# A change to a kernel

A Trainium2 kernel in Tile for eight cores. Each change is traced through the code before it is run; then its result is given, and at the end why.

## The inputs

From the reference program:

~~~python
kernel_name = 'mk_seq_postln_d1_jaxref_r4_b9ac87'
~~~

The reference program's inputs, by name, type and shape, before any split over the cores:

~~~text
L0_attn_x: bfloat16 [4, 1024, 256]
L0_attn_Wq: bfloat16 [256, 256]
L0_attn_Wk: bfloat16 [256, 256]
L0_attn_Wv: bfloat16 [256, 512]
L0_attn_Wg: bfloat16 [256, 512]
L0_attn_gk_w1: bfloat16 [256, 16]
L0_attn_gk_w2: bfloat16 [16, 256]
L0_attn_gk_b: bfloat16 [256]
L0_attn_Wo: bfloat16 [512, 256]
L0_attn_rms_w: bfloat16 [128]
L0_ffn_w1_w: bfloat16 [1024, 256]
L0_ffn_w1_s: bfloat16 [1024]
L0_ffn_w2_w: bfloat16 [1024, 256]
L0_ffn_w2_s: bfloat16 [1024]
L0_ffn_h1_w: bfloat16 [1024, 1024]
L0_ffn_h1_s: bfloat16 [1024]
L0_ffn_h2_w: bfloat16 [1024, 1024]
L0_ffn_h2_s: bfloat16 [1024]
L0_ffn_w3_w: bfloat16 [256, 1024]
L0_ffn_w3_s: bfloat16 [256]
~~~

## The kernel

This version passes the check below.

~~~python
import numpy as np
import ml_dtypes
import concourse.bass as bass
from concourse import mybir
BF = mybir.dt.bfloat16
F32 = mybir.dt.float32
I32 = mybir.dt.int32
ACT = mybir.ActivationFunctionType
ALU = mybir.AluOpType
LEVELS = (64, 32, 16, 8, 4, 2, 1)
FINE = (16, 8, 4, 2, 1)
FW = 16 * len(FINE) + 32
def input_shard_spec():
    return {"L0_attn_x": (("core_a", "core_b"), None, None)}
def _consts():
    s = np.arange(128)[:, None]
    t = np.arange(128)[None, :]
    cols = []
    for h in LEVELS:
        r = (t // (2 * h)) * 2 * h + h - 1
        left = (t % (2 * h)) < h
        cols.append(np.where(left, (s > t) & (s <= r), (s > r) & (s <= t)))
    cols.append(s <= t)
    emask = np.concatenate(cols, 1).astype(np.float32)
    strict = (s > t).astype(np.float32)
    ident = np.eye(128, dtype=np.float32)
    j = np.arange(128)[:, None] % 32
    fine = []
    for h in FINE:
        i = np.array([x for x in range(32) if (x % (2 * h)) >= h])[None, :]
        fine.append((i // (2 * h) == j // (2 * h)) & ((j % (2 * h)) < h))
    fine.append(np.arange(32)[None, :] == j)
    fine = np.concatenate(fine, 1).astype(np.float32)
    blk = ((s // 64) == (np.arange(256)[None, :] // 128)).astype(np.float32)
    ones = np.ones((128, 128), np.float32)
    small = np.concatenate([strict, ident, np.zeros((128, 128), np.float32), ident, ones, fine, blk], 1)
    return [c.astype(ml_dtypes.bfloat16) for c in (emask, small, ident)]
def kernel(tc, ins, outs):
    nc = tc.nc
    I = {k[3:]: v for k, v in ins.items()}
    out = outs[0]
    emask_np, small_np, ident_np = _consts()
    emask_d = nc.inline_tensor(emask_np, name="emask")
    ident_d = nc.inline_tensor(ident_np, name="ident")
    small_d = nc.inline_tensor(small_np, name="smallc")
    x = I["attn_x"]
    with (
        tc.sbuf_pool(name="keep", bufs=1) as keep,
        tc.sbuf_pool(name="work", bufs=2) as work,
        tc.psum_pool(name="psa", bufs=4) as psa,
        tc.psum_pool(name="psf", bufs=4) as psf,
    ):
        def K(shape, name, dt=BF):
            return keep.tile(shape, dt, name=name)
        def W(shape, tag, dt=BF, bufs=None):
            return work.tile(shape, dt, name=tag, tag=tag, bufs=bufs)
        def A(shape, dt=F32, nm="pa"):
            return psa.tile(shape, dt, name=nm, tag="pa")
        def F(shape, dt=F32, nm="pf"):
            return psf.tile(shape, dt, name=nm, tag="pf")
        def mm(o, l, r, start=True, stop=True):
            return nc.tensor.matmul(o, lhsT=l, rhs=r, start=start, stop=stop)
        V, S, G = nc.vector, nc.scalar, nc.gpsimd
        pid = nc.partition_id()
        half = pid % 2
        ident = K([128, 128], "ident")
        smallc = K([128, small_np.shape[1]], "smallc")
        emask = K([128, 1024], "emask")
        xloc = K([128, 4, 256], "xloc")
        xprev = K([128, 4, 256], "xprev")
        xpT = K([128, 2, 512], "xpT")
        xT = K([128, 2, 512], "xT")
        w1g = K([128, 2, 48], "w1g")
        w2g = K([65, 256], "w2g")
        wq = K([128, 2, 256], "wq")
        wk = K([128, 2, 256], "wk")
        wv = K([128, 2, 512], "wv")
        wg = K([128, 2, 512], "wg")
        wo = K([128, 4, 256], "wo")
        rmsw = K([128, 1], "rmsw")
        svec = K([32, 128], "svec")
        s3b = K([128, 256], "s3b")
        w1T = K([128, 2, 1024], "w1T")
        w2T = K([128, 2, 1024], "w2T")
        h1T = K([128, 8, 1024], "h1T")
        h2T = K([128, 8, 1024], "h2T")
        w3T = K([128, 8, 256], "w3T")
        def kpr(name):
            return I[name].rearrange("(k p) r -> p k r", p=128)
        w1r = K([128, 2, 16], "w1r")
        warm = K([128, 512], "warm")
        w2r = K([16, 256], "w2r")
        V.memset(warm[:], 0.0)
        S.dma_start(ident[:], ident_d[:, :])
        S.dma_start(w1r[:], kpr("attn_gk_w1"))
        S.dma_start(w2r[:], I["attn_gk_w2"][:, :])
        S.dma_start(w2g[64:65, :], I["attn_gk_b"][:].unsqueeze(0))
        table = K([128, 1], "table")
        S.activation(table[:], warm[:, 0:1], ACT.Softplus, scale=-1.0)
        nc.sync.dma_start(xloc[:], x[0, bass.ds(half * 512, 512), :].rearrange("(c p) d -> p c d", p=128))
        G.dma_start(xprev[:], x[0, 0:512, :].rearrange("(c p) d -> p c d", p=128))
        G.dma_start(wk[:], kpr("attn_Wk"))
        nc.sync.dma_start(wq[:], kpr("attn_Wq"))
        nc.sync.dma_start(emask[:], emask_d[:, :])
        G.dma_start(wv[:], kpr("attn_Wv"))
        nc.sync.dma_start(smallc[:], small_d[:, :])
        G.dma_start(wg[:], kpr("attn_Wg"))
        nc.sync.dma_start_transpose(w1T[:], I["ffn_w1_w"][:, :])
        nc.sync.dma_start_transpose(w2T[:], I["ffn_w2_w"][:, :])
        nc.sync.dma_start_transpose(h1T[:], I["ffn_h1_w"][:, :])
        nc.sync.dma_start_transpose(h2T[:], I["ffn_h2_w"][:, :])
        nc.sync.dma_start_transpose(w3T[:], I["ffn_w3_w"][:, :])
        V.memset(w1g[:], 0.0)
        V.memset(w2g[0:64, :], 0.0)
        V.tensor_copy(w1g[:, :, 0:16], w1r[:])
        V.tensor_copy(w1g[:, :, 32:48], w1r[:])
        V.tensor_copy(w2g[0:16, :], w2r[:])
        V.tensor_copy(w2g[32:48, :], w2r[:])
        wps = psa.tile([128, 512], F32, name="warm_ps", tag="pa")
        for _ in range(11):
            mm(wps[:], warm[:, 0:128], warm[:])
        strict = smallc[:, 0:128]
        identr = (smallc[:, 128:384], smallc[:, 256:512])
        ones = smallc[:, 512:640]
        fmask = smallc[:, 640:640 + FW]
        h1sb = {}
        for nm in ("l", "p"):
            h1sb[nm] = K([65, 512], "h1sb" + nm)
            V.memset(h1sb[nm][:], 0.0)
            V.memset(h1sb[nm][64:65, :], 1.0)
        flags = K([128, 2], "flags", F32)
        flag = K([128, 1], "flag", F32)
        V.memset(flags[:, 0:1], 0.0)
        V.memset(flags[:, 1:2], 1.0)
        AT = [K([128, 8, 128], f"AT{h}") for h in range(2)]
        for h in range(2):
            G.memset(AT[h][:], 0.0)
        def transposed(dst, src, hf, copy):
            tp = A([128, 2, 256], BF, nm="tp_transposed")
            for dt in range(2):
                for c2 in range(2):
                    nc.tensor.transpose(tp[:, dt, c2 * 128:(c2 + 1) * 128], src[:, hf * 2 + c2, dt * 128:(dt + 1) * 128], ident[:])
            copy(dst[:, :, hf * 256:hf * 256 + 256], tp[:])
        sp = {nm: K([128, 4, 256], "sp" + nm) for nm in ("l", "p")}
        def gates(nm, xt, hf):
            ts = slice(hf * 256, hf * 256 + 256)
            hp = A([48, 256], nm="hp_gates")
            for kt in range(2):
                mm(hp[:], w1g[:, kt, :], xt[:, kt, ts], kt == 0, kt == 1)
            hs = h1sb[nm]
            S.copy(hs[0:48, ts], hp[:])
            V.tensor_tensor(hs[32:48, ts], hp[32:48, :], hs[32:48, ts], ALU.subtract)
            gp = A([128, 2, 256], nm="gp_gates")
            for i in range(2):
                m = hf * 2 + i
                mm(gp[:, i, :], hs[:, m * 128:(m + 1) * 128], w2g[:])
            return S.activation(sp[nm][:, hf * 2:hf * 2 + 2, :], gp[:], ACT.Softplus, scale=-1.0)
        kd = {nm: K([128, 4, 256], "kd" + nm) for nm in ("l", "p")}
        qT = K([128, 2, 512], "qT")
        kT = K([128, 2, 512], "kT")
        vt = K([128, 4, 512], "vt")
        gt = K([128, 4, 512], "gt")
        E = K([128, 8, 2, 512], "E")
        X = K([128, 7, 2, 512], "X")
        qi = K([128, 2, 512], "qi")
        exps = []
        def exp(dst, src):
            with tc.issue_after(softplus_last):
                exps.append(S.activation(dst, src, ACT.Exp, scale=-1.0 / 16))
        def keys(nm, xt, hf):
            dp = F([128, 2, 256], nm="dp_keys")
            for i in range(2):
                m = hf * 2 + i
                later = range(m + 1, 4) if nm == "p" else ()
                mm(dp[:, i, :], strict, sp[nm][:, m, :], True, not len(later))
                for k in later:
                    mm(dp[:, i, :], ones, sp[nm][:, k, :], False, k == 3)
            ed = W([128, 2, 256], "ed")
            exp(ed[:], dp[:])
            kp = F([128, 2, 256], nm="kp_keys")
            for i in range(2):
                m = hf * 2 + i
                for kt in range(2):
                    mm(kp[:, i, :], xt[:, kt, m * 128:(m + 1) * 128], wk[:, kt, :], kt == 0, kt == 1)
            V.tensor_tensor(kd[nm][:, hf * 2:hf * 2 + 2, :], kp[:], ed[:], ALU.mult)
        def qk(hf, pool):
            ts = slice(hf * 256, hf * 256 + 256)
            for w, dst, sc in ((wk, kT, 1.0), (wq, qT, 0.125)):
                kp = pool([128, 2, 256], nm="kp_qk")
                for pr in range(2):
                    for kt in range(2):
                        mm(kp[:, pr, :], w[:, kt, pr * 128:(pr + 1) * 128], xT[:, kt, ts], kt == 0, kt == 1)
                S.activation(dst[:, :, ts], kp[:], ACT.Copy, scale=sc)
        def values(m):
            vp = F([128, 512], nm="vp_values")
            for kt in range(2):
                mm(vp[:], xT[:, kt, m * 128:(m + 1) * 128], wv[:, kt, :], kt == 0, kt == 1)
            S.copy(vt[:, m, :], vp[:])
        def zgate(h):
            zp = F([128, 512], nm="zp_zgate")
            for kt in range(2):
                mm(zp[:], wg[:, kt, h * 128:(h + 1) * 128], xT[:, kt, :], kt == 0, kt == 1)
            th = W([128, 512], "gth")
            with tc.issue_after(softplus_last):
                S.activation(th[:], zp[:], ACT.Tanh, scale=0.5)
            V.scalar_tensor_tensor(gt[:, h, :], th[:], 1.0, zp[:], ALU.add, ALU.mult)
        def decays(hf, pool):
            t0, t1 = hf * 256, hf * 256 + 256
            for g in range(2):
                for m in (2 * hf, 2 * hf + 1):
                    for pr in range(2):
                        ep = pool([128, 4, 128], nm="ep_decays")
                        mm(ep[:], sp["l"][:, m, pr * 128:(pr + 1) * 128], emask[:, g * 512:(g + 1) * 512])
                        exp(E[:, g * 4:g * 4 + 4, pr, m * 128:(m + 1) * 128], ep[:])
                for l in range(g * 4, min(g * 4 + 4, 7)):
                    h = LEVELS[l]
                    def v(t, a):
                        return t.rearrange("p r (n two h) -> p r n two h", two=2, h=h)[:, :, :, a, :]
                    for a, src in ((0, kT), (1, qT)):
                        V.tensor_tensor(v(X[:, l, :, t0:t1], a), v(src[:, :, t0:t1], a), v(E[:, l, :, t0:t1], a), ALU.mult)
            return V.tensor_tensor(qi[:, :, t0:t1], qT[:, :, t0:t1], E[:, 7, :, t0:t1], ALU.mult)
        st = [K([128, 2, 128], f"st{m}") for m in range(4)]
        def entering():
            V.tensor_copy(flag[:], flags[:, bass.ds(half, 1)])
            gT = K([128, 2, 256], "gT")
            gps = F([128, 2, 256], nm="gps_entering")
            for dt in range(2):
                for m in range(4):
                    mm(gps[:, dt, :], xprev[:, m, dt * 128:(dt + 1) * 128], kd["p"][:, m, :], m == 0, m == 3)
            S.copy(gT[:], gps[:])
            s0p = F([128, 2, 128], nm="s0p_entering")
            for hd in range(4):
                for dt in range(2):
                    mm(s0p[hd % 2 * 64:hd % 2 * 64 + 64, hd // 2, :], gT[:, dt, hd * 64:(hd + 1) * 64], wv[:, dt, hd * 128:(hd + 1) * 128], dt == 0, dt == 1)
            V.tensor_scalar(st[0][:], s0p[:], flag[:], None, ALU.mult)
        def states(m):
            up = F([128, 2, 128], nm="up_states")
            for hd in range(4):
                mm(up[hd % 2 * 64:hd % 2 * 64 + 64, hd // 2, :], kd["l"][:, m, hd * 64:(hd + 1) * 64], vt[:, m, hd * 128:(hd + 1) * 128])
            for pr in range(2):
                c = m * 128 + 127
                V.scalar_tensor_tensor(st[m + 1][:, pr, :], st[m][:, pr, :], E[:, 7, pr, c:c + 1], up[:, pr, :], ALU.mult, ALU.add)
        def scores(hf):
            at = AT[hf]
            fm = W([128, 8, FW], "fm")
            acc = fm[:, :, FW - 32:FW]
            for a in range(2):
                rows = slice(a * 64, a * 64 + 64)
                off = A([128, 4, 128], nm="off_scores")
                fine = A([128, 4, FW], nm="fine_scores")
                for c2 in range(2):
                    for pr in range(2):
                        ch = c2 * 2 + pr
                        t0 = hf * 256 + c2 * 128
                        mm(off[0:64, ch, 64:128], X[rows, 0, pr, t0:t0 + 64], X[rows, 0, pr, t0 + 64:t0 + 128])
                for c2 in range(2):
                    for pr in range(2):
                        ch = c2 * 2 + pr
                        for b in range(2):
                            t0 = hf * 256 + c2 * 128 + b * 64
                            mm(off[64 * b:64 * b + 32, ch, 64 * b + 32:64 * b + 64], X[rows, 1, pr, t0:t0 + 32], X[rows, 1, pr, t0 + 32:t0 + 64])
                for c2 in range(2):
                    for pr in range(2):
                        ch = c2 * 2 + pr
                        for li, h in enumerate(FINE):
                            for b in range(4):
                                t0 = hf * 256 + c2 * 128 + b * 32
                                xb = X[rows, li + 2, pr, t0:t0 + 32]
                                xr = xb.rearrange("p (n two h) -> p n two h", two=2, h=h)[:, :, 1, :]
                                mm(fine[32 * b:32 * b + 32, ch, li * 16:li * 16 + 16], xb, xr)
                        for b in range(4):
                            t0 = hf * 256 + c2 * 128 + b * 32
                            mm(fine[32 * b:32 * b + 32, ch, FW - 32:FW], kT[rows, pr, t0:t0 + 32], qT[rows, pr, t0:t0 + 32])
                ai = slice(a * 4, a * 4 + 4)
                V.tensor_tensor(fm[:, ai, :], fine[:], fmask.unsqueeze(1).to_broadcast([128, 4, FW]), ALU.mult)
                S.copy(at[0:64, ai, 64:128], off[0:64, :, 64:128])
                S.copy(at[0:32, ai, 32:64], off[0:32, :, 32:64])
                S.copy(at[64:96, ai, 96:128], off[64:96, :, 96:128])
            for li, h in enumerate(FINE):
                av = acc.rearrange("p c (n two h) -> p c n two h", two=2, h=h)[:, :, :, 1, :]
                fv = fm[:, :, li * 16:li * 16 + 16].rearrange("p c (n h) -> p c n h", h=h)
                V.tensor_tensor(av, av, fv, ALU.add)
            for b in range(4):
                (V.tensor_copy if b < 2 else S.copy)(at[32 * b:32 * b + 32, :, 32 * b:32 * b + 32], acc[32 * b:32 * b + 32, :, :])
        def rsqrt(xin, n, tag):
            y = W([128, n], tag + "y", F32)
            t = W([128, n], tag + "t", F32)
            V.tensor_scalar(y[:].bitcast(I32), xin.bitcast(I32), -0.5, 1597463007.0, ALU.mult, ALU.add)
            for _ in range(2):
                V.tensor_tensor(t[:], y[:], y[:], ALU.mult)
                V.scalar_tensor_tensor(t[:], t[:], -0.5, xin, ALU.mult, ALU.mult)
                V.scalar_tensor_tensor(y[:], t[:], 1.5, y[:], ALU.add, ALU.mult)
            return y
        def layernorm(yp, dst, tag):
            stt = W([128, 2, 6], tag + "st", F32)
            mv = W([128, 2, 2], tag + "mv", F32)
            ve = W([128, 2], tag + "ve", F32)
            for c2 in range(2):
                V.bn_stats(stt[:, c2, :], yp[:, c2, :])
                V.bn_aggr(mv[:, c2, :], stt[:, c2, :])
            V.tensor_scalar(ve[:], mv[:, :, 1], 1e-5, None, ALU.add)
            r = rsqrt(ve[:], 2, tag)
            for c2 in range(2):
                V.tensor_scalar(dst[:, c2, :], yp[:, c2, :], mv[:, c2, 0:1], r[:, c2:c2 + 1], ALU.subtract, ALU.mult)
        x1T = K([128, 2, 512], "x1T")
        def attn_out(hf):
            t0 = hf * 256
            og = W([128, 4, 256], "og")
            ogr = W([128, 4, 256], "ogr")
            msp = A([128, 8], nm="msp_attn_out")
            for a in range(2):
                rows = slice(a * 64, a * 64 + 64)
                op = A([128, 2, 256], nm="op_attn_out")
                for pr in range(2):
                    hd = pr * 2 + a
                    for c2 in range(2):
                        m = hf * 2 + c2
                        o = op[:, pr, c2 * 128:(c2 + 1) * 128]
                        mm(o, vt[:, m, hd * 128:(hd + 1) * 128], AT[hf][:, a * 4 + c2 * 2 + pr, :], True, False)
                        mm(o, st[m][rows, pr, :], qi[rows, pr, m * 128:(m + 1) * 128], False, True)
                sq = W([128, 2, 256], "sq")
                S.activation(sq[:], op[:], ACT.Square, scale=128 ** -0.5)
                V.tensor_tensor(ogr[:, a::2, :], op[:], gt[:, a::2, t0:t0 + 256], ALU.mult)
                for pr in range(2):
                    for c2 in range(2):
                        col = a * 4 + pr * 2 + c2
                        mm(msp[:, col:col + 1], sq[:, pr, c2 * 128:(c2 + 1) * 128], ones[:, 0:1])
            mse = W([128, 8], "mse", F32)
            V.tensor_scalar(mse[:], msp[:], 1e-5, None, ALU.add)
            r = rsqrt(mse[:], 8, "rms")
            rb16 = W([128, 8], "rb16")
            V.tensor_copy(rb16[:], r[:])
            for a in range(2):
                rb = A([128, 4, 128], nm="rb_attn_out")
                for k in range(4):
                    mm(rb[:, k, :], rb16[:, a * 4 + k:a * 4 + k + 1].to_broadcast([128, 128]), ident[:])
                V.tensor_tensor(og[:, a::2, :], ogr[:, a::2, :], rb[:].rearrange("p (r c) t -> p r (c t)", r=2), ALU.mult)
            yp = A([128, 2, 256], nm="yp_attn_out")
            for c2 in range(2):
                tt = t0 + c2 * 128
                for hd in range(4):
                    mm(yp[:, c2, :], og[:, hd, c2 * 128:(c2 + 1) * 128], wos[:, hd, :], hd == 0, False)
                for dt in range(2):
                    mm(yp[:, c2, :], xT[:, dt, tt:tt + 128], identr[dt], False, dt == 1)
            x1 = W([128, 2, 256], "x1")
            layernorm(yp, x1, "ln1")
            tp = A([128, 2, 256], BF, nm="tp_attn_out")
            for dt in range(2):
                for c2 in range(2):
                    nc.tensor.transpose(tp[:, dt, c2 * 128:(c2 + 1) * 128], x1[:, c2, dt * 128:(dt + 1) * 128], ident[:])
            V.tensor_copy(x1T[:, :, t0:t0 + 256], tp[:])
        hA = K([128, 8, 512], "hA")
        hB = K([128, 8, 512], "hB")
        hC = hA
        mine = [K([128, 2, 256], f"mine{h}") for h in range(2)]
        every = [K([128, 8, 512], f"every{h}") for h in range(2)]
        def ffn(hf):
            ts = slice(hf * 256, hf * 256 + 256)
            for ot in range(8):
                yp = F([128, 2, 256], nm="yp_ffn")
                for w, wT in enumerate((w1T, w2T)):
                    for kt in range(2):
                        mm(yp[:, w, :], wT[:, kt, ot * 128:(ot + 1) * 128], x1T[:, kt, ts], kt == 0, kt == 1)
                th = W([128, 256], "fth")
                S.activation(th[:], yp[:, 0, :], ACT.Tanh, scale=s1h[:, ot:ot + 1])
                aa = W([128, 256], "faa", F32)
                V.scalar_tensor_tensor(aa[:], th[:], 1.0, yp[:, 0, :], ALU.add, ALU.mult)
                V.scalar_tensor_tensor(hA[:, ot, ts], aa[:], s12[:, ot:ot + 1], yp[:, 1, :], ALU.mult, ALU.mult)
            for src, dst, wT, so in ((hA, hB, h1T, 16), (hB, hC, h2T, 24)):
                for ot in range(8):
                    yp = F([128, 256], nm="yp_ffn")
                    for kt in range(8):
                        mm(yp[:], wT[:, kt, ot * 128:(ot + 1) * 128], src[:, kt, ts], kt == 0, kt == 7)
                    with tc.issue_after(exps[-1].ins):
                        S.activation(dst[:, ot, ts], yp[:], ACT.Gelu, scale=sc[:, so + ot:so + ot + 1])
            zp = F([128, 2, 256], nm="zp_ffn")
            for c2 in range(2):
                tt = hf * 256 + c2 * 128
                for kt in range(8):
                    mm(zp[:, c2, :], hC[:, kt, tt:tt + 128], w3s[:, kt, :], kt == 0, False)
                for dt in range(2):
                    mm(zp[:, c2, :], x1T[:, dt, tt:tt + 128], identr[dt], False, dt == 1)
            layernorm(zp, mine[hf], "ln2")
        def give(hf):
            with tc.collective(replica_groups=[list(range(8))], shared_outs=[every[hf][:]], sems=1) as cc:
                (recv,) = cc.sems
                cc.remote_dma_broadcast_einops(every[hf][:], mine[hf][:].rearrange("p c d -> p (c d)"), remote_sem=recv, repeat="R p f -> S p R f")
                cc.wait_inc(recv, 16, acquire=[every[hf][:]])
            for r in range(8):
                t0 = (r % 2) * 512 + hf * 256
                nc.sync.dma_start(
                    out[r // 2, t0:t0 + 256, :].rearrange("(c p) d -> p c d", p=128),
                    every[hf][:, r, :].rearrange("p (c d) -> p c d", c=2),
                )
        transposed(xT, xloc, 0, V.tensor_copy)
        gates("l", xT, 0)
        transposed(xpT, xprev, 0, S.copy)
        transposed(xpT, xprev, 1, V.tensor_copy)
        transposed(xT, xloc, 1, S.copy)
        gates("p", xpT, 0)
        gates("p", xpT, 1)
        softplus_last = gates("l", xT, 1).ins
        qk(0, F)
        qi0 = decays(0, A).ins
        for h in range(4):
            zgate(h)
        scores(0)
        values(0)
        values(1)
        keys("p", xpT, 0)
        keys("p", xpT, 1)
        keys("l", xT, 0)
        entering()
        states(0)
        G.dma_start(wo[:], kpr("attn_Wo"))
        G.dma_start(rmsw[:], I["attn_rms_w"][:].unsqueeze(1))
        for i, n in enumerate(("w1_s", "w2_s", "h1_s", "h2_s")):
            G.dma_start(svec[i * 8:(i + 1) * 8, :], I["ffn_" + n].rearrange("(o p) -> o p", p=128))
        G.dma_start(s3b[:], I["ffn_w3_s"][:].unsqueeze(0).to_broadcast([128, 256]))
        wos = K([128, 4, 256], "wos")
        with tc.issue_after(qi0):
            V.tensor_scalar(wos[:], wo[:], rmsw[:], 0.5, ALU.mult, ALU.mult)
        attn_out(0)
        qk(1, F)
        decays(1, F)
        keys("l", xT, 1)
        states(1)
        values(2)
        states(2)
        values(3)
        scores(1)
        scp = F([128, 32], BF, nm="scp_give")
        nc.tensor.transpose(scp[:], svec[:], ident[0:32, 0:32])
        sc = K([128, 32], "sc", F32)
        V.tensor_copy(sc[:], scp[:])
        s1h = K([128, 8], "s1h", F32)
        s12 = K([128, 8], "s12", F32)
        V.tensor_scalar(s1h[:], sc[:, 0:8], 0.5, None, ALU.mult)
        V.tensor_tensor(s12[:], s1h[:], sc[:, 8:16], ALU.mult)
        w3s = K([128, 8, 256], "w3s")
        for k in range(8):
            G.tensor_tensor(w3s[:, k, :], w3T[:, k, :], s3b[:], ALU.mult)
        attn_out(1)
        ffn(0)
        give(0)
        ffn(1)
        give(1)
~~~

## The check

Each version is built for the chip and then run in the instruction-level simulator with its race detector on. The run must end, and the outputs must be finite and agree with the reference within bounds. A version can fail by a data race, a semaphore race, a deadlock, NaN or inf, wrong values, a read of memory that it has not written, or a refusal by the build. The simulator fills memory that was never written with NaN and refuses most reads of bytes that still belong to an earlier tile. Tile gives a tile its slot at its first write; tiles of one tag take their slots in the order in which the code first writes them, while other ready work may be reordered; a deadlock over slots is found when the kernel is built. The race detector takes semaphore waits and drains, with what follows from them, as order. Queue order serves between TensorE's matmuls and transposes, except in the row-tile case below; on another engine it does not order a compute instruction's write after an earlier compute instruction's read, whatever the distance. It also counts as data races, when nothing orders them, two engines on one PSUM bank and 32-partition quadrant, reads included; two matmuls from different row tiles of one tiling mode into one bank and quadrant; and two Pool instructions in which different Q7 cores both read or both write the same 16 partitions, the cores being counted from each operand's start partition. A wait on an engine's compute instruction covers its earlier compute instructions. Most reads of SBUF or PSUM bytes last written under another tensor's name are refused, padding included.

## Change 1, to the kernel above

~~~diff
--- before.py
+++ after.py
@@ -135,22 +135,22 @@
         AT = [K([128, 8, 128], f"AT{h}") for h in range(2)]
         for h in range(2):
             G.memset(AT[h][:], 0.0)
-        def transposed(dst, src, hf, copy):
-            tp = A([128, 2, 256], BF, nm="tp_transposed")
+        def transposed(dst, src, hf, copy, pool):
+            tp = pool([128, 2, 256], BF, nm="tp_transposed")
             for dt in range(2):
                 for c2 in range(2):
                     nc.tensor.transpose(tp[:, dt, c2 * 128:(c2 + 1) * 128], src[:, hf * 2 + c2, dt * 128:(dt + 1) * 128], ident[:])
             copy(dst[:, :, hf * 256:hf * 256 + 256], tp[:])
         sp = {nm: K([128, 4, 256], "sp" + nm) for nm in ("l", "p")}
-        def gates(nm, xt, hf):
+        def gates(nm, xt, hf, pool):
             ts = slice(hf * 256, hf * 256 + 256)
-            hp = A([48, 256], nm="hp_gates")
+            hp = pool([48, 256], nm="hp_gates")
             for kt in range(2):
                 mm(hp[:], w1g[:, kt, :], xt[:, kt, ts], kt == 0, kt == 1)
             hs = h1sb[nm]
             S.copy(hs[0:48, ts], hp[:])
             V.tensor_tensor(hs[32:48, ts], hp[32:48, :], hs[32:48, ts], ALU.subtract)
-            gp = A([128, 2, 256], nm="gp_gates")
+            gp = pool([128, 2, 256], nm="gp_gates")
             for i in range(2):
                 m = hf * 2 + i
                 mm(gp[:, i, :], hs[:, m * 128:(m + 1) * 128], w2g[:])
@@ -167,8 +167,18 @@
         def exp(dst, src):
             with tc.issue_after(softplus_last):
                 exps.append(S.activation(dst, src, ACT.Exp, scale=-1.0 / 16))
+        kk = {nm: K([128, 4, 256], "kk" + nm) for nm in ("l", "p")}
+        zs = K([128, 4, 512], "zs")
+        th = K([128, 4, 512], "th")
         def keys(nm, xt, hf):
-            dp = F([128, 2, 256], nm="dp_keys")
+            kp = F([128, 2, 256], nm="kp_keys")
+            for i in range(2):
+                m = hf * 2 + i
+                for kt in range(2):
+                    mm(kp[:, i, :], xt[:, kt, m * 128:(m + 1) * 128], wk[:, kt, :], kt == 0, kt == 1)
+            V.tensor_copy(kk[nm][:, hf * 2:hf * 2 + 2, :], kp[:])
+        def decayed(nm, hf):
+            dp = F([128, 2, 256], nm="dp_decayed")
             for i in range(2):
                 m = hf * 2 + i
                 later = range(m + 1, 4) if nm == "p" else ()
@@ -177,16 +187,11 @@
                     mm(dp[:, i, :], ones, sp[nm][:, k, :], False, k == 3)
             ed = W([128, 2, 256], "ed")
             exp(ed[:], dp[:])
-            kp = F([128, 2, 256], nm="kp_keys")
-            for i in range(2):
-                m = hf * 2 + i
-                for kt in range(2):
-                    mm(kp[:, i, :], xt[:, kt, m * 128:(m + 1) * 128], wk[:, kt, :], kt == 0, kt == 1)
-            V.tensor_tensor(kd[nm][:, hf * 2:hf * 2 + 2, :], kp[:], ed[:], ALU.mult)
-        def qk(hf, pool):
+            V.tensor_tensor(kd[nm][:, hf * 2:hf * 2 + 2, :], kk[nm][:, hf * 2:hf * 2 + 2, :], ed[:], ALU.mult)
+        def qk(hf):
             ts = slice(hf * 256, hf * 256 + 256)
             for w, dst, sc in ((wk, kT, 1.0), (wq, qT, 0.125)):
-                kp = pool([128, 2, 256], nm="kp_qk")
+                kp = F([128, 2, 256], nm="kp_qk")
                 for pr in range(2):
                     for kt in range(2):
                         mm(kp[:, pr, :], w[:, kt, pr * 128:(pr + 1) * 128], xT[:, kt, ts], kt == 0, kt == 1)
@@ -195,15 +200,17 @@
             vp = F([128, 512], nm="vp_values")
             for kt in range(2):
                 mm(vp[:], xT[:, kt, m * 128:(m + 1) * 128], wv[:, kt, :], kt == 0, kt == 1)
-            S.copy(vt[:, m, :], vp[:])
+            (V.tensor_copy if m % 2 else S.copy)(vt[:, m, :], vp[:])
         def zgate(h):
             zp = F([128, 512], nm="zp_zgate")
             for kt in range(2):
                 mm(zp[:], wg[:, kt, h * 128:(h + 1) * 128], xT[:, kt, :], kt == 0, kt == 1)
-            th = W([128, 512], "gth")
-            with tc.issue_after(softplus_last):
-                S.activation(th[:], zp[:], ACT.Tanh, scale=0.5)
-            V.scalar_tensor_tensor(gt[:, h, :], th[:], 1.0, zp[:], ALU.add, ALU.mult)
+            V.tensor_copy(zs[:, h, :], zp[:])
+        def gate():
+            for h in range(0, 4, 2):
+                with tc.issue_after(softplus_last):
+                    S.activation(th[:, h:h + 2, :], zs[:, h:h + 2, :], ACT.Tanh, scale=0.5)
+                G.scalar_tensor_tensor(gt[:, h:h + 2, :], th[:, h:h + 2, :], 1.0, zs[:, h:h + 2, :], ALU.add, ALU.mult)
         def decays(hf, pool):
             t0, t1 = hf * 256, hf * 256 + 256
             for g in range(2):
@@ -392,24 +399,32 @@
                     out[r // 2, t0:t0 + 256, :].rearrange("(c p) d -> p c d", p=128),
                     every[hf][:, r, :].rearrange("p (c d) -> p c d", c=2),
                 )
-        transposed(xT, xloc, 0, V.tensor_copy)
-        gates("l", xT, 0)
-        transposed(xpT, xprev, 0, S.copy)
-        transposed(xpT, xprev, 1, V.tensor_copy)
-        transposed(xT, xloc, 1, S.copy)
-        gates("p", xpT, 0)
-        gates("p", xpT, 1)
-        softplus_last = gates("l", xT, 1).ins
-        qk(0, F)
-        qi0 = decays(0, A).ins
-        for h in range(4):
-            zgate(h)
-        scores(0)
+        transposed(xT, xloc, 0, V.tensor_copy, A)
+        gates("l", xT, 0, A)
+        transposed(xT, xloc, 1, S.copy, A)
+        transposed(xpT, xprev, 0, V.tensor_copy, F)
+        transposed(xpT, xprev, 1, V.tensor_copy, F)
+        gates("l", xT, 1, A)
+        gates("p", xpT, 0, F)
+        softplus_last = gates("p", xpT, 1, F).ins
+        qk(0)
         values(0)
         values(1)
         keys("p", xpT, 0)
         keys("p", xpT, 1)
         keys("l", xT, 0)
+        for h in range(4):
+            zgate(h)
+        qk(1)
+        keys("l", xT, 1)
+        values(2)
+        values(3)
+        qi0 = decays(0, A).ins
+        decayed("p", 0)
+        decayed("p", 1)
+        decayed("l", 0)
+        scores(0)
+        gate()
         entering()
         states(0)
         G.dma_start(wo[:], kpr("attn_Wo"))
@@ -421,13 +436,10 @@
         with tc.issue_after(qi0):
             V.tensor_scalar(wos[:], wo[:], rmsw[:], 0.5, ALU.mult, ALU.mult)
         attn_out(0)
-        qk(1, F)
         decays(1, F)
-        keys("l", xT, 1)
+        decayed("l", 1)
         states(1)
-        values(2)
         states(2)
-        values(3)
         scores(1)
         scp = F([128, 32], BF, nm="scp_give")
         nc.tensor.transpose(scp[:], svec[:], ident[0:32, 0:32])
~~~

### Trace

1. The diff by hunk.
 - `transposed` and `gates` take a `pool` argument, so tp, hp and gp may sit in tag pa or pf.
 - New keep tiles: `kk` (two of [128,4,256]), `zs` and `th` ([128,4,512] each), all bf16.
 - `keys` now does only the key product, evacuated to `kk`. The new `decayed` does the decay product, Exp and the multiply into `kd`.
 - `qk` always uses F. `values` copies odd m on VectorE.
 - `zgate` copies zp to `zs`. The new `gate` does Tanh over two heads, then `G.scalar_tensor_tensor` into `gt`. Work tag gth goes.
 - The call order is rewritten: `softplus_last` is now from `gates("p", xpT, 1, F)`, and half-1 qk, keys and values move ahead of `attn_out(0)`.

2. Names. `gate` reads `th` from the enclosing function. `ffn` assigns `th = W([128, 256], "fth")`, which is local to `ffn`, so it does not rebind the outer one. `softplus_last` is a closure name read by `exp` and `gate`. It is bound before `decays(0, A)`, the first caller of `exp`, and `qi0` is bound before `issue_after(qi0)`. `exps` is filled long before `exps[-1].ins` in `ffn`. The tile names kkl, kkp, zs and th occur nowhere else in keep. No name is left unbound.

3. SBUF space, in bytes per partition, with 32-byte rounding.
 - Constants and x tiles: ident 256, smallc 1008·2 = 2016, emask 2048, four x tiles 8192. Sum 12512.
 - w1g 192, w2g 512, wq and wk 2048, wv, wg and wo 6144, svec 256, s3b 512. Sum 22176.
 - w1T and w2T 8192, h1T and h2T 32768, w3T 4096. Sum 67232.
 - w1r 64, warm 1024, w2r 512, h1sb 2048, AT 4096, sp 4096, kd 4096. Sum 83168.
 - qT and kT 4096, vt and gt 8192, E 16384, X 14336, qi 2048. Sum 128224.
 - New kk 4096, zs 4096, th 4096. Sum 140512.
 - st 2048, gT 1024, x1T 2048, hA and hB 16384, mine 2048, every 16384, wos 2048, sc, s1h and s12 192, w3s 4096. Sum 186784.
 - rmsw, table, flags and flag 128. Keep is 186912.
 - Work, two buffers each: ed 1024, fm 1792, og 2048, ogr 2048, sq 1024, x1 1024, fth 512, faa 1024 make 10496, doubled 20992. The small tags (mse, rb16, rmsy, rmst, and the two layernorm sets) make 512, doubled 1024. Work is 22016.
 The total is 208928. The Trainium skill's SBUF page gives about 208 KiB usable after the descriptor scratch. There are about 3,900 bytes to spare.

4. PSUM slots. Tags pa and pf have four banks each, eight in all. The largest new user is [128,2,256] F32, 2 KiB, one bank. A bf16 tp of 1 KiB also fits one bank.

5. Can the new slot order deadlock? First writes in pf: tp p0, tp p1, hp p0, gp p0, hp p1, gp p1, kp_qk twice, vp 0, vp 1, three kp_keys, four zp, two kp_qk, kp_keys, vp 2, vp 3, three dp_decayed, gps. In pa: warm, tp 0, hp l0, gp l0, tp 1, hp l1, gp l1, then eight `ep` for half 0, then off and fine of `scores`.
 The fifth pf tile, hp p1, needs tp p0 released. Its reader is `V.tensor_copy`, which needs only the transposes. The first `ep` waits for a pa release by earlier gate work; its Exp waits on `softplus_last`, whose gp is the sixth pf tile and depends on nothing in the decays. Each `zp` now frees after one copy instead of after Tanh. Every release hangs on work earlier in the code, so no cycle forms.

6. `issue_after`. The Tanh in `gate` is on ScalarE, the engine of `softplus_last`, and sits inside the block; the Pool instruction is outside it. Softplus of `gates("l", xT, 1, A)` is traced earlier but carries no edge to the Exps. If it ran later it would still be ordered before its own sp readers by data, and a table reload costs time only.

7. Who writes each moved read first?
 - `decayed("p", 0)`, m=0, reads sp p of 0 to 3: `later = range(1, 4)`, written by both p gates. m=1 sums 2 and 3. `decayed("p", 1)`, m=3 has an empty `later`, so stop is true on the first matmul.
 - `kk["p"][:, 0:2]` and `[:, 2:4]` come from `keys("p", xpT, 0)` and `(…, 1)`. `kk["l"]` halves 0 and 1 come from the two l calls.
 - `entering` reads all of kd p, completed by both decayed p calls. `states(0)` and `states(1)` read kd l half 0; `states(2)` reads half 1, after `decayed("l", 1)`.
 - `states(2)` takes `E[:, 7, pr, 383:384]`, written by `decays(1, F)`. `states(m)` for m=0, 1, 2 reads vt 0 to 2, and `attn_out(1)` reads vt 2 and 3, all now early.
 - `qk(1)` writes kT and qT columns 256 to 511. `decays(0)` and `scores(0)` read columns 0 to 255.
 - `attn_out(0)` reads `gt[:, a::2, 0:256]`: a=0 takes heads 0 and 2, a=1 takes 1 and 3. `gate` writes 0:2 and 2:4 in full before it.
 Every byte has a writer first.

8. Accumulation in shared banks. In `keys`, slice i=0 finishes kt 0 and 1 before i=1 starts. The second start clears bits over the bank, not data, and i=0 is already complete. In `decayed` likewise, i=0 ends before i=1 begins. In `gates`, hp has one group; gp has two single matmuls. No partial sum is cleared.

9. Row tiles. The moved matmuls in `keys`, `decayed`, `zgate` and `qk` contract over 128 partitions, and gates' second over 65 from partition 0. None introduces a second row tile in a bank. `scores` is untouched, and keeps a separate off and fine for each a.

10. The new Pool instruction. `th`, `zs` and `gt` are all SBUF, so the rule against GpSimd touching PSUM holds; copying zp to `zs` makes this possible. All three operands start at partition 0 and span 128, so core k always works on its own 16 partitions, also beside the AT memsets and the `w3s` products. The inputs come from ScalarE and VectorE and the output goes to VectorE, with Tile placing the waits. Does Pool accept this opcode with an immediate and two bf16 inputs? The Trainium skill does not say for this instruction; it names an elementwise two-input add as legal there. Nothing printed forbids it, but this stays the one open operand question.

11. The other new engine choices. `V.tensor_copy` of vp, zp and kp has one PSUM input and an SBUF bf16 output: legal. The multiply in `decayed` has two SBUF inputs both starting at partition 0, the same quadrant, so the VectorE hang clause is not met. Odd `values` on VectorE and even on ScalarE use distinct banks.

12. Numbers. Key products and gate pre-activations now take an extra bf16 rounding. kd was already rounded to bf16, and gt too, so the change is about one more part in 256 at worst on factors, with layer norms after. The formula (tanh(z/2)+1)·z and the 0.5 folded into wos are unchanged. The bounds are not printed, but the scale matches the surrounding bf16 tiles.

13. Weighing. Order, slots, bank groups and space close. The remaining risks are Pool's acceptance of `scalar_tensor_tensor`, the margin of about 3,900 bytes, and the extra rounding. The riskiest new access is the Pool read of `th` and `zs` with its write of `gt`; `G.scalar_tensor_tensor(gt[:, h:h + 2, :], ...)` on whole SBUF tiles, traced ahead of `attn_out(0)`, closes it. The forecast is that the version passes.

Verdict before the run: it passes the check (chance of passing: 80 in 100).

### Result

The version was refused by the build.

~~~text
ValueError: I-658: Engine Pool is invalid for TensorScalarPtr instruction. Must be DVE. A scalar_tensor_tensor runs only on the Vector engine (DVE), and the compiler refuses the program. Use nc.vector.scalar_tensor_tensor
~~~

## Trying a fix

The message refuses a TensorScalarPtr instruction on Engine Pool and requires DVE, naming scalar_tensor_tensor. The kernel has one such call outside VectorE: `G.scalar_tensor_tensor(gt[:, h:h + 2, :], ...)` in `gate`, added by the change. The former line in `zgate` issued the same operation through V. Step 10 left the opcode's acceptance on Pool open; its arguments about partitions and PSUM do not decide it. The repair can compute (th + 1) * zs on an engine that accepts the fused form. Moving that call to V supplies this with the same arithmetic. Splitting it into two Pool adds and products would add a bf16 rounding if the intermediate were bf16. All other printed scalar_tensor_tensor calls already use V, and the remaining Pool compute calls are memset and the tensor_tensor products into `w3s`, already in the passing kernel.

~~~diff
--- before.py
+++ after.py
@@ -211,5 +211,5 @@
                 with tc.issue_after(softplus_last):
                     S.activation(th[:, h:h + 2, :], zs[:, h:h + 2, :], ACT.Tanh, scale=0.5)
-                G.scalar_tensor_tensor(gt[:, h:h + 2, :], th[:, h:h + 2, :], 1.0, zs[:, h:h + 2, :], ALU.add, ALU.mult)
+                V.scalar_tensor_tensor(gt[:, h:h + 2, :], th[:, h:h + 2, :], 1.0, zs[:, h:h + 2, :], ALU.add, ALU.mult)
         def decays(hf, pool):
             t0, t1 = hf * 256, hf * 256 + 256
~~~

VectorE accepts this instruction, and both tensor inputs start at partition 0 in SBUF, so the patch adds no quadrant mismatch and no PSUM access. No tile or slot changes: the space total stays at 208928 bytes by step 3. Tile orders the call after Tanh and before `attn_out(0)`. What remains is a fault hidden by the early refusal, in slot order, space or the extra bf16 rounding of zs and kk; each looked closed on tracing. Chance of passing: 86 in 100.

The patched version passed the check.

The run confirms that this one-line patch clears the refusal and that no second fault appears in the check; the patched version was not run on a chip. It cures the fault, adding no order beyond what the data needs. It gives up the change's move of the gate arithmetic to Pool, while `zs`, `gate` and the new call order stay. A Pool form built from `tensor_tensor`, the opcode of the `w3s` products, is untested here; it would add a bf16 rounding only if its intermediate were bf16, since an fp32 tile could hold th + 1.

## Why change 1 failed

The rule is one of opcode and engine: a fused `scalar_tensor_tensor` belongs to VectorE, wherever its operands lie. It comes from the build's message. Before the change the `V` prefix in `zgate` protected this arithmetic. Copying the gate to SBUF in `zs` removed the PSUM obstacle to Pool, but not the opcode's.

On a chip. The build refuses this version, so no program exists and nothing reaches a chip.

The trace in hindsight. Step 10 went wrong. It asked the right question, "Does Pool accept this opcode with an immediate and two bf16 inputs?", but wrote "Nothing printed forbids it", left the point as "the one open operand question" and did not settle it. Its claim that copying zp to `zs` "makes this possible" is false, and an allowed `tensor_tensor` add says nothing of a fused two-operation instruction.

The code gave a hint: in the passing kernel every `scalar_tensor_tensor` carries `V`, while `G` issues only DMAs, `memset` and `tensor_tensor`. That is a hint, not a proof.

Step 13 then said that the call, traced ahead of `attn_out(0)`, "closes it". Order closes the data dependence, not the question whether the engine takes the opcode.

The space sum of step 3 recounts to 208928 bytes, with about 3,900 to spare. The patched version passed with the same tiles and call order, so no second fault showed in the check.

To carry over. When a change moves an instruction to another engine, check the opcode itself as well as operand memory and partitions; by this message `scalar_tensor_tensor` must stay on VectorE, though Pool takes `tensor_tensor`.
